# A change to a kernel

A Trainium2 kernel in raw Bass. Each change is traced through the code before it is run; then its result is given, and at the end why.

## The kernel

This version passes the check below. Parts that the changes do not touch are left out, as marked.

~~~python
from contextlib import ExitStack
import concourse.bass as bass
from concourse import mybir
ALU = mybir.AluOpType
ACT = mybir.ActivationFunctionType
F32 = mybir.dt.float32
BF16 = mybir.dt.bfloat16
I32 = mybir.dt.int32
AX = mybir.AxisListType.X
P = 128
CREDIT = 2
DEEP = 4
EPS = 1e-5
DROPPED = -1e30
def wait_all(eng, passed, *waits):
    for sem, value in waits:
        eng.wait_ge(sem, value)
    eng.sem_inc(passed, 1)
class Steps:
    def __init__(self, eng, sem, base, passed=None):
        self.eng, self.sem, self.base, self.n, self.passed = eng, sem, base, 0, passed
    def then(self, ins):
        ins.then_inc(self.sem, 1)
        self.n += 1
        if self.passed is not None:
            wait_all(self.eng, self.passed, (self.sem, self.base + self.n))
        else:
            self.eng.wait_ge(self.sem, self.base + self.n)
def spread(ap, shape):
    return ap.to_broadcast(shape)
class Net:
    def __init__(self, nc, ctx, t, B, S, D):
        self.nc, self.t, self.B, self.S, self.D = nc, t, B, S, D
        self.T = S // P
        self.H = ctx.enter_context(nc.sbuf_tensor("H", [P, B, self.T, D], F32))
        self.ident = ctx.enter_context(nc.sbuf_tensor("ident", [P, P], F32))
        self.used = []
    def semaphore(self, ctx, name):
        sem = ctx.enter_context(self.nc.semaphore(name))
# ... lines 40 to 48 left out
def centre_and_variance(nc, st, x, total, centred, square, shape):
    D = shape[-1]
    st.then(nc.vector.reduce_sum(total, x, axis=AX))
    st.then(nc.vector.scalar_tensor_tensor(centred, total.unsqueeze(2).to_broadcast(shape), -1.0 / D, x,
                                           ALU.mult, ALU.add))
    st.then(nc.vector.tensor_tensor(square, centred, centred, ALU.mult))
    return nc.vector.reduce_sum(total, square, axis=AX)
def token_stage(net, X):
    nc, t, B, S, D, T = net.nc, net.t, net.B, net.S, net.D, net.T
    PAIRS = B // 2
    N = 2 * S
    NT = 2 * T
    NK = 4
    KW = t["tok_W"].shape[0]
    SHAPE = [P, NT, D]
    LN_STEPS = 3
    with ExitStack() as ctx:
        def sb(name, shape, dt=F32):
            return ctx.enter_context(nc.sbuf_tensor(name, shape, dt))
        def sem(name):
            return net.semaphore(ctx, name)
# ... lines 70 to 81 left out
        affine = sb("affine", [P, 4, D])
        half = sb("half", [P, NT])
        ids = [sb(f"ids{k}", [P, NK, N], I32) for k in range(2)]
        hot = [sb(f"hot{k}", [P, NK, N], BF16) for k in range(2)]
        total = sb("total", [P, NT])
        rstd = sb("rstd", [P, NT])
        cen = sb("cen", SHAPE)
        sq = sb("sq", SHAPE)
# ... lines 90 to 92 left out
        loaded = sem("loaded")
        set_up = sem("set_up")
# ... lines 95 to 102 left out
        dve_step = sem("dve_step")
        var_ready = sem("var_ready")
        pool_step = sem("pool_step")
        pool_passed, dve_passed = sem("pool_passed"), sem("dve_passed")
        rstd_ready = sem("rstd_ready")
# ... lines 108 to 230 left out
def mamba_stage(net, X, layer):
    nc, t, B, S, D, T = net.nc, net.t, net.B, net.S, net.D, net.T
    NC, NS = t["m_A_log"].shape[2:4]
    R = t["m_dtproj_w"].shape[1]
    BC = 2 * NS
    DT0 = 3 * BC
    L = layer
    with ExitStack() as ctx:
        def sb(name, shape, dt=F32):
            return ctx.enter_context(nc.sbuf_tensor(f"m{L}_{name}", shape, dt))
        def sem(name):
            return net.semaphore(ctx, f"m{L}_{name}")
        def bank(name):
            return ctx.enter_context(nc.psum_tensor(f"m{L}_{name}", [P, S], F32))
# ... lines 245 to 256 left out
        pick = sb("pick", [DT0, BC, P], BF16)
        pick_row = sb("pick_row", [DT0, BC])
        half = sb("half", [P, T])
        sq = sb("sq", [P, T, D])
        ssq = sb("ssq", [P, T])
        rstd = sb("rstd", [P, T])
        xn = sb("xn", [P, T, 2, D])
        xT = sb("xT", [P, S + 3])
        u = [sb(f"u{k}", [P, NC, S]) for k in range(2)]
        gate = [sb(f"gate{k}", [P, NC, S]) for k in range(2)]
        dt = [sb(f"dt{k}", [P, NC, S]) for k in range(2)]
        dtu = [sb(f"dtu{k}", [P, NC, S]) for k in range(2)]
        parts = [sb(f"parts{k}", [DT0, S], BF16) for k in range(2)]
# ... lines 270 to 288 left out
        loaded, pads, w_step, weights_ready = sem("loaded"), sem("pads"), sem("w_step"), sem("weights_ready")
        decay_ready = sem("decay_ready")
        sq_ready, ssq_ready, var_eps, rstd_ready = sem("sq_ready"), sem("ssq_ready"), sem("var_eps"), sem("rstd_ready")
        xn_ready, xT_ps_ready, xT_ready = sem("xn_ready"), sem("xT_ps_ready"), sem("xT_ready")
# ... lines 293 to 302 left out
        pool_passed = sem("pool_passed")
# ... lines 304 to 312 left out
        LOADS = 12
# ... lines 314 to 316 left out
        def _(sp):
# ... lines 318 to 331 left out
        def _(pool):
# ... lines 333 to 365 left out
            def first():
# ... lines 367 to 387 left out
        def _(act):
# ... lines 389 to 401 left out
            def activate(r, k):
                for j in range(2 * NC):
# ... lines 404 to 408 left out
                    bias = conv_b[:, j:j + 1] if j < NC else 0.0
# ... lines 410 to 451 left out
            def first():
# ... lines 453 to 481 left out
        def _(dve):
# ... lines 483 to 499 left out
            def normalise(r):
                dve.wait_ge(rstd_ready, r + 1)
                dve.wait_ge(xT_ps_ready, r)
                shape = [P, T, 2, D]
# ... lines 504 to 546 left out
            def first():
# ... lines 548 to 579 left out
        def _(pe):
# ... lines 581 to 583 left out
            def transpose(r):
                pe.wait_ge(xn_ready, r + 1)
                pe.wait_ge(dt_ps_read, r * NC)
                for m in range(T):
                    last = nc.tensor.transpose(W0[:, m * P:(m + 1) * P], xn[:, m].rearrange("p a d -> p (a d)"), net.ident[:])
                last.then_inc(xT_ps_ready, 1)
# ... lines 590 to 647 left out
            def first():
# ... lines 649 to 688 left out
def mamba_end_stage(net, X):
    nc, t, B, S, D, T = net.nc, net.t, net.B, net.S, net.D, net.T
    G = 4 if B % 4 == 0 else 2
    SHAPE = [P, G * T, D]
    with ExitStack() as ctx:
        def sb(name, shape, dt=F32):
            return ctx.enter_context(nc.sbuf_tensor(f"e_{name}", shape, dt))
        affine = sb("affine", [P, 3, D])
        half = sb("half", [P, G * T])
        total = sb("total", [P, G * T])
        rstd = sb("rstd", [P, G * T])
        sq = sb("sq", SHAPE)
        v = sb("v", SHAPE)
        cen = sb("cen", SHAPE)
        loaded = net.semaphore(ctx, "e_loaded")
        set_up = net.semaphore(ctx, "e_set_up")
        dve_step = net.semaphore(ctx, "e_dve_step")
        var_ready = net.semaphore(ctx, "e_var_ready")
        pool_step = net.semaphore(ctx, "e_pool_step")
        pool_passed = net.semaphore(ctx, "e_pool_passed")
        rstd_ready = net.semaphore(ctx, "e_rstd_ready")
        block = ctx.enter_context(nc.Block())
        @block.sync
        def _(sp):
            for k, name in enumerate(("normf_w", "post_g", "post_b")):
                sp.dma_start(affine[:, k, :], t[name].partition_broadcast(P)).then_inc(loaded, 16)
        @block.gpsimd
        def _(pool):
            nc.gpsimd.memset(half[:], -0.5).then_inc(set_up, 1)
            pool.wait_ge(set_up, 1)
            with pool.Fori(0, 2 * (B // G)) as i:
                wait_all(pool, pool_passed, (var_ready, i + 1))
                st = Steps(pool, pool_step, i)
                st.then(nc.gpsimd.tensor_scalar(rstd[:], total[:], 1.0 / D, EPS, ALU.mult, ALU.add))
                nc.gpsimd.tensor_tensor(rstd[:], rstd[:], half[:], ALU.pow).then_inc(rstd_ready, 1)
        @block.vector
        def _(dve):
            dve.wait_ge(loaded, 48)
            STEPS = 9
            def vec(k):
                return affine[:, k, :].unsqueeze(1).to_broadcast(SHAPE)
            with dve.Fori(0, B // G) as i:
                x = X[:, bass.ds(i * G, G)].rearrange("p b t d -> p (b t) d")
                h = net.H[:, bass.ds(i * G, G)].rearrange("p b t d -> p (b t) d")
                r = rstd[:].unsqueeze(2).to_broadcast(SHAPE)
                st = Steps(dve, dve_step, i * STEPS)
                st.then(nc.vector.tensor_tensor(sq[:], x, x, ALU.mult))
                nc.vector.reduce_sum(total[:], sq[:], axis=AX).then_inc(var_ready, 1)
                dve.wait_ge(rstd_ready, i * 2 + 1)
                st.then(nc.vector.tensor_tensor(v[:], x, r, ALU.mult))
                st.then(nc.vector.tensor_tensor(v[:], v[:], vec(0), ALU.mult))
                centre_and_variance(nc, st, v[:], total[:], cen[:], sq[:], SHAPE).then_inc(var_ready, 1)
                dve.wait_ge(rstd_ready, i * 2 + 2)
                st.then(nc.vector.tensor_tensor(v[:], cen[:], r, ALU.mult))
                st.then(nc.vector.tensor_tensor(v[:], v[:], vec(1), ALU.mult))
# ... lines 744 to 969 stand in the diff
        def sb(n, shape, dt=F32):
            return ctx.enter_context(nc.sbuf_tensor(f"a_{n}", shape, dt))
        def sem(n):
            return net.semaphore(ctx, f"a_{n}")
        def ps(n, shape):
            return ctx.enter_context(nc.psum_tensor(f"a_{n}", shape, F32))
        wq = sb("wq", [D + 1, D])
# ... lines 977 to 981 left out
        half = sb("half", [P, T])
        total = sb("total", [P, T])
        rstd = sb("rstd", [P, T])
        cen = sb("cen", [P, T, D])
        sq = sb("sq", [P, T, D])
        xn = sb("xn", [P, T, D])
        xT = sb("xT", [D + 1, S])
# ... lines 989 to 1000 left out
        loaded, set_up, wvo_ps_ready, wvo_ready = sem("loaded"), sem("set_up"), sem("wvo_ps_ready"), sem("wvo_ready")
        dve_step, var_ready, pool_step, rstd_ready = sem("dve_step"), sem("var_ready"), sem("pool_step"), sem("rstd_ready")
        xn_ready, xT_ps_ready, xT_ready = sem("xn_ready"), sem("xT_ps_ready"), sem("xT_ready")
# ... lines 1004 to 1006 left out
        sT_ready, p_ready, o_ready, row_done = sem("sT_ready"), sem("p_ready"), sem("o_ready"), sem("row_done")
        pool_passed, pe_passed = sem("pool_passed"), sem("pe_passed")
        block = ctx.enter_context(nc.Block())
        LOADS = 6
        @block.sync
        def _(sp):
# ... lines 1013 to 1016 left out
            sp.dma_start(bo[:], t["a_bo"].partition_broadcast(P)).then_inc(loaded, 16)
            sp.dma_start(wvo[:, D:D + 2], t["a_first"]).then_inc(loaded, 16)
        @block.gpsimd
        def _(pool):
            nc.gpsimd.memset(half[:], -0.5).then_inc(set_up, 1)
            nc.gpsimd.memset(xT[:], 1.0).then_inc(set_up, 1)
            nc.gpsimd.memset(kT[:], 1.0).then_inc(set_up, 1)
            nc.gpsimd.memset(v[:], 1.0).then_inc(set_up, 1)
            pool.wait_ge(set_up, 4)
            with pool.Fori(0, B) as i:
                wait_all(pool, pool_passed, (var_ready, i + 1))
                st = Steps(pool, pool_step, i)
                st.then(nc.gpsimd.tensor_scalar(rstd[:], total[:], 1.0 / D, EPS, ALU.mult, ALU.add))
                nc.gpsimd.tensor_tensor(rstd[:], rstd[:], half[:], ALU.pow).then_inc(rstd_ready, 1)
        @block.scalar
        def _(act):
            act.wait_ge(set_up, 4)
            act.wait_ge(loaded, 16 * LOADS)
            act.wait_ge(wvo_ps_ready, 1)
            nc.scalar.copy(wvo[:, 0:D], ring[0][0:D + 1, 0:D]).then_inc(wvo_ready, 1)
            with act.Fori(0, B) as r:
                act.wait_ge(xT_ps_ready, r + 1)
                nc.scalar.copy(xT[0:D, :], ring[0][0:D, :]).then_inc(xT_ready, 1)
# ... lines 1040 to 1042 left out
                nc.scalar.copy(kT[0:D, :], ring[0][0:D, :]).then_inc(qk_copied, 1)
                act.wait_ge(v_ps_ready, r + 1)
                act.wait_ge(o_ready, r)
                nc.scalar.copy(v[:, :, 0:D], v_ps[:, :, 0:D]).then_inc(v_ready, 1)
                act.wait_ge(max_ps_ready, r + 1)
                nc.scalar.mul(qT[D:D + 1, :], ring[0][D:D + 1, :], -1.0).then_inc(max_ready, 1)
                for m in range(T):
                    act.wait_ge(sT_ready, r * T + (m + 1))
                    nc.scalar.activation(pT[m][:], ring[(m + 1) % 2][:], ACT.Exp).then_inc(p_ready, 1)
        @block.vector
        def _(dve):
            dve.wait_ge(loaded, 16 * LOADS)
            full = [P, T, D]
            STEPS = 3 + 2 + 3
            with dve.Fori(0, B) as r:
                st = Steps(dve, dve_step, r * STEPS)
                h = net.H[:, bass.ds(r, 1)].rearrange("p a t d -> p (a t) d")
                centre_and_variance(nc, st, h, total[:], cen[:], sq[:], full).then_inc(var_ready, 1)
                dve.wait_ge(rstd_ready, r + 1)
                nc.vector.tensor_tensor(xn[:], cen[:], rstd[:].unsqueeze(2).to_broadcast(full), ALU.mult).then_inc(xn_ready, 1)
# ... lines 1063 to 1076 left out
        def _(pe):
# ... lines 1078 to 1081 left out
            with pe.Fori(0, B) as r:
# ... lines 1083 to 1107 left out
                pe.wait_ge(row_done, r * 2)
# ... lines 1109 to 1113 left out
def tower(nc, t, out, stages=5):
    B, S, D = out.shape
    with ExitStack() as ctx:
        net = Net(nc, ctx, t, B, S, D)
        with nc.sbuf_tensor("X", [P, B, S // P, D], F32) as X:
# ... lines 1119 to 1136 left out
        else:
            with nc.semaphore("dbg") as dbg, nc.Block() as block:
                @block.sync
                def _(sp):
                    sp.dma_start(out.rearrange("b (t p) d -> p b t d", p=P), net.H[:]).then_inc(dbg, 16)
                    sp.wait_ge(dbg, 16)
def lay_out(i):
    import numpy as np
    def c(*a, axis=0):
        return np.concatenate([np.asarray(x) for x in a], axis)
# ... lines 1147 to 1152 left out
    D = W.shape[0]
    tables = [("et", 0, 0, 0), ("fc", 0, 16, 64), ("sc", 1, 0, 0), ("of", 2, 0, 0), ("tt", 3, 0, 0), ("rc", 3, 16, 64)]
    E = np.zeros((33, 4, P), np.float32)
# ... lines 1156 to 1162 left out
    E[32, 0, 0:64] = 1
    b = np.zeros((1, 4, D), np.float32)
    b[0, 0] = a["L0_tok_b"]
    t |= {"tok_E": E, "tok_W": Wt, "tok_b": b, "vocab": ids, "tok_gamma": a["L0_tok_gamma"], "tok_beta": a["L0_tok_beta"],
# ... lines 1167 to 1169 left out
    NL, _, E2 = inw.shape
    NC = E2 // 2 // P
    def channels(x):
        return np.ascontiguousarray(x.reshape(NL, NC, P, *x.shape[2:]).swapaxes(1, 2))
    xp = a["L0_attn_xproj_w"]
    R, NS = a["L0_attn_dtproj_w"].shape[2], a["L0_attn_A_log"].shape[2]
    bc = xp[:, R:]
    rows = c(bc, bc, bc, xp[:, :R], axis=1).transpose(0, 2, 1)
    t |= {"m_in_w": c(inw, inw, axis=1), "m_norm_w": c(a["L0_attn_norm_w"], a["L0_attn_norm_w"], axis=1)[:, :, None],
          "m_conv_w": a["L0_attn_conv_w"][:, :, 0, :].transpose(0, 2, 1), "m_conv_b": channels(a["L0_attn_conv_b"]),
          "m_xproj_w": channels(rows), "m_dtproj_w": a["L0_attn_dtproj_w"].transpose(0, 2, 1),
          "m_dtproj_b": channels(a["L0_attn_dtproj_b"]), "m_A_log": channels(a["L0_attn_A_log"]),
          "m_D": channels(a["L0_attn_D_param"]), "m_out_w": channels(a["L0_attn_outproj_w"].transpose(0, 2, 1))}
# ... lines 1183 to 1192 stand in the diff
    experts("f1", a["L1_ffn_w1"].transpose(0, 2, 1), a["L1_ffn_b1"], a["L1_ffn_w2"], a["L1_ffn_b2"],
            a["L1_ffn_gate_w"], a["L1_ffn_gate_b"])
    t |= {"f1_gamma": a["L1_ffn_gamma"], "f1_beta": a["L1_ffn_beta"]}
    wq, wk, bq, bk = a["L1_attn_Wq"], a["L1_attn_Wk"], a["L1_attn_bq"], a["L1_attn_bk"]
    t |= {"a_wq": c(wq.T, bq[None]), "a_wk": c(wk.T, bk[None]), "a_wv": c(a["L1_attn_Wv"], a["L1_attn_bv"][:, None], axis=1),
          "a_wo": a["L1_attn_Wo"].T, "a_bo": a["L1_attn_bo"],
          "a_first": c(c(wq[0:1].T, bq[None, 0:1]), c(wk[0:1].T, bk[None, 0:1]), axis=1)}
    return {k: np.ascontiguousarray(v) for k, v in t.items()}
def kernel(**inputs):
# ... lines 1202 to 1206 left out
    t = {k: nc.dram_tensor(f"in_{k}", v.shape, mybir.dt.from_np(v.dtype), kind="ExternalInput").ap() for k, v in arrays.items()}
    B, S = inputs["x"].shape
    D = inputs["L0_tok_W"].shape[0]
    out = nc.dram_tensor("out", (B, S, D), F32, kind="ExternalOutput").ap()
    tower(nc, t, out)
    return _run(nc, [{f"in_{k}": v for k, v in arrays.items()}], core_ids=[0]).results[0]["out"]
~~~

## The check

Each version is built for the chip and then run in the instruction-level simulator with its race detector on. The run must end, and the outputs must be finite and agree with the reference within bounds. A version can fail by a data race, a semaphore race, a deadlock, NaN or inf, wrong values, a read of memory that it has not written, or a refusal by the build. The simulator fills memory that was never written with NaN and refuses most reads of bytes that still belong to an earlier tile. The race detector takes semaphore waits and drains, with what follows from them, as order. Queue order serves between TensorE's matmuls and transposes, except in the row-tile case below; on another engine it does not order a compute instruction's write after an earlier compute instruction's read, whatever the distance. It also counts as data races, when nothing orders them, two engines on one PSUM bank and 32-partition quadrant, reads included; two matmuls from different row tiles of one tiling mode into one bank and quadrant; and two Pool instructions in which different Q7 cores both read or both write the same 16 partitions, the cores being counted from each operand's start partition. A wait on an engine's compute instruction covers its earlier compute instructions. Most reads of SBUF or PSUM bytes last written under another tensor's name are refused, padding included.

## Change 1, to the kernel above

~~~diff
--- before.py
+++ after.py
@@ -744,226 +744,381 @@
                 st.then(nc.vector.tensor_tensor(v[:], v[:], vec(2), ALU.add))
                 nc.vector.tensor_tensor(h, h, v[:], ALU.add)
                 assert st.n == STEPS
+AT_E = {'centre': 0, 'variance': 1, 'take': 3, 'xn': 3, 'turn_x': 5, 'turn_x2': 1, 'gates': 7, 'best': 8, 'second': 9,
+        'softmax': 10, 'parts': 12, 'turn_weights': 13, 'turn_y': 2}
+AT_A = {'yT': 1, 'xT': 5, 'xT2': 6, 'exp': 10, 'combT': 14}
 def experts_stage(net, name, final_out):
     nc, t, B, S, D, T = net.nc, net.t, net.B, net.S, net.D, net.T
     E = t[f"{name}_gate"].shape[1]
     J = t[f"{name}_w1"].shape[1]
     PER = J // E
-    EG = 2
+    LAG = 2
+    RING = 4
+    PARTS = 3 * E
+    final = final_out is not None
     with ExitStack() as ctx:
         def sb(n, shape, dt=F32):
             return ctx.enter_context(nc.sbuf_tensor(f"{name}_{n}", shape, dt))
         def sem(n):
             return net.semaphore(ctx, f"{name}_{n}")
-        def ps(n, shape):
-            return ctx.enter_context(nc.psum_tensor(f"{name}_{n}", shape, F32))
-        w1 = sb("w1s", [D + 1, J, P])
+        def bank(n):
+            return ctx.enter_context(nc.psum_tensor(f"{name}_{n}", [P, S], F32))
+        w1 = [sb(f"w1s{k}", [2 * D, J, P], BF16) for k in range(3)]
+        w1_whole = sb("w1_whole", [2 * D, J, P])
+        b1 = sb("b1s", [P, J])
         w2 = sb("w2s", [P, J, D])
-        b2 = sb("b2s", [E, D])
-        w_gate = sb("w_gate", [D + 1, E])
+        b2 = sb("b2s", [PARTS, D])
+        w_gate = [sb(f"w_gate{k}", [2 * D, E], BF16) for k in range(3)]
+        w_gate_whole = sb("w_gate_whole", [2 * D, E])
+        gate_b = sb("gate_b", [P, E])
         order = sb("order", [P, E])
         affine = sb("affine", [P, 2, D])
+        pick_row = sb("pick_row", [PARTS, E])
+        pick = sb("pick", [PARTS, E, P], BF16)
+        ident16 = sb("ident16", [P, P], BF16)
         half = sb("half", [P, T])
-        total = sb("total", [P, T])
-        rstd = sb("rstd", [P, T])
-        cen = sb("cen", [P, T, D])
-        sq = sb("sq", [P, T, D])
+        total, rstd = sb("total", [P, T]), sb("rstd", [P, T])
+        cen, sq = sb("cen", [P, T, D]), sb("sq", [P, T, D])
         xn = [sb(f"xn{k}", [P, T, D]) for k in range(2)]
-        xT = sb("xT", [D + 1, S])
+        x_rest = sb("x_rest", [P, T, D])
+        x_parts = sb("x_parts", [P, 2, T, 2, D], BF16)
+        xT = [sb(f"xT{k}", [2 * D, 2, S], BF16) for k in range(2)]
         g = sb("g", [P, T, E])
         best = sb("best", [P, 4, T])
         mark = [sb(f"mark{k}", [P, T, E]) for k in range(4)]
         prob = sb("prob", [P, 4, T])
         comb = sb("comb", [P, T, E])
-        combT = sb("combT", [E, S])
-        hid = [sb(f"hid{k}", [P, S]) for k in range(2)]
-        weighted = sb("weighted", [P, EG * T, D])
-        acc = [sb(f"acc{k}", [P, T, D]) for k in range(2)]
-        tr = ps("tr", [P, S])
-        small = ps("small", [P, T, E])
-        h_ps = [ps(f"h_ps{k}", [P, S]) for k in range(2)]
-        y_ps = [ps(f"y_ps{k}", [P, EG * T, D]) for k in range(2)]
-        b_ps = ps("b_ps", [P, T, D])
-        ct_ps = ps("ct_ps", [P, S])
-        loaded, set_up = sem("loaded"), sem("set_up")
-        dve_step, var_ready, pool_step, rstd_ready = sem("dve_step"), sem("var_ready"), sem("pool_step"), sem("rstd_ready")
-        xn_ready, xT_ps_ready, xT_ready, gates_ready = sem("xn_ready"), sem("xT_ps_ready"), sem("xT_ready"), sem("gates_ready")
-        diff_ready, exp_ready = sem("diff_ready"), sem("exp_ready")
-        comb_ready, combT_ps_ready, combT_ready, b_ready = sem("comb_ready"), sem("combT_ps_ready"), sem("combT_ready"), sem("b_ready")
-        hid_ps_ready, hid_ready, hid_used = sem("hid_ps_ready"), sem("hid_ready"), sem("hid_used")
-        y_ready, y_taken, row_done = sem("y_ready"), sem("y_taken"), sem("row_done")
+        parts = sb("parts", [P, T, 3, E], BF16)
+        combT16 = [sb(f"combT16_{k}", [PARTS, S], BF16) for k in range(2)]
+        combT = [sb(f"combT{k}", [PARTS, S]) for k in range(2)]
+        hid = [sb(f"hid{k}", [P, S]) for k in range(RING)]
+        relu = [sb(f"relu{k}", [P, S]) for k in range(2)]
+        yT = sb("yT", [D, S])
+        joined = sb("joined", [P, T, D])
+        total2, rstd2 = sb("total2", [P, T]), sb("rstd2", [P, T])
+        cen2, sq2 = sb("cen2", [P, T, D]), sb("sq2", [P, T, D])
+        result = [sb(f"result{k}", [P, T, D]) for k in range(2)]
+        h_ps = [bank(f"h_ps{k}") for k in range(2)]
+        c_ps = [bank(f"c_ps{k}") for k in range(2)]
+        y_ps = [bank(f"y_ps{k}") for k in range(2)]
+        front_ps, back_ps = bank("front_ps"), bank("back_ps")
+        loaded, set_up, made = sem("loaded"), sem("set_up"), sem("made")
+        front_step, back_step, pool_step = sem("front_step"), sem("back_step"), sem("pool_step")
+        var_ready, rstd_ready, xn_ready = sem("var_ready"), sem("rstd_ready"), sem("xn_ready")
+        xT_ps_ready, xT_ready, gates_ready = sem("xT_ps_ready"), sem("xT_ready"), sem("gates_ready")
+        diff_ready, exp_ready, parts_ready = sem("diff_ready"), sem("exp_ready"), sem("parts_ready")
+        combT_ps_ready, combT_ready = sem("combT_ps_ready"), sem("combT_ready")
+        relu_ready = sem("relu_ready")
+        h_ready, hid_ready = sem("h_ready"), sem("hid_ready")
+        y_ready, yT_ready, back_ready, back_taken = sem("y_ready"), sem("yT_ready"), sem("back_ready"), sem("back_taken")
+        var2_ready, row_done = sem("var2_ready"), sem("row_done")
         stored = [sem(f"stored{k}") for k in range(2)]
-        pool_passed, pe_passed = sem("pool_passed"), sem("pe_passed")
+        pool_passed, pe_passed, dve_passed = sem("pool_passed"), sem("pe_passed"), sem("dve_passed")
         block = ctx.enter_context(nc.Block())
-        GROUPS = E // EG
-        NLN = 2 if final_out is not None else 1
-        LOADS = 5 + 2 * (final_out is not None)
+        LOADS = 7 + 2 * final
+        full, small = [P, T, D], [P, T, E]
+        POOL_STEPS = 1 + (1 + 1 + 3) * final
+        MADE = 4 + 2 * 5
+        FRONT_STEPS = 3 + 5 + 4 + 4 + 4 + 3 + 3 + 4
+        BACK_STEPS = 4
+        def row_of_H(r):
+            return net.H[:, bass.ds(r, 1)].rearrange("p a t d -> p (a t) d")
         @block.sync
         def _(sp):
-            sp.dma_start(w1[:], t[f"{name}_w1"]).then_inc(loaded, 16)
+            sp.dma_start(w1_whole[:], t[f"{name}_w1"]).then_inc(loaded, 16)
+            sp.dma_start(b1[:], t[f"{name}_b1"]).then_inc(loaded, 16)
             sp.dma_start(w2[:], t[f"{name}_w2"]).then_inc(loaded, 16)
             sp.dma_start(b2[:], t[f"{name}_b2"]).then_inc(loaded, 16)
-            sp.dma_start(w_gate[:], t[f"{name}_gate"]).then_inc(loaded, 16)
+            sp.dma_start(w_gate_whole[:], t[f"{name}_gate"]).then_inc(loaded, 16)
+            sp.dma_start(gate_b[:], t[f"{name}_gate_b"].partition_broadcast(P)).then_inc(loaded, 16)
             sp.dma_start(order[:], t[f"{name}_order"]).then_inc(loaded, 16)
-            if final_out is not None:
+            if final:
                 sp.dma_start(affine[:, 0, :], t["f1_gamma"].partition_broadcast(P)).then_inc(loaded, 16)
                 sp.dma_start(affine[:, 1, :], t["f1_beta"].partition_broadcast(P)).then_inc(loaded, 16)
                 out = final_out.rearrange("b (t p) d -> b p t d", p=P)
                 with sp.Fori(0, B // 2) as i:
                     for k in range(2):
                         sp.wait_ge(row_done, i * 2 + (k + 1))
-                        sp.dma_start(out[i * 2 + k], acc[k][:]).then_inc(stored[k], 16)
+                        sp.dma_start(out[i * 2 + k], result[k][:]).then_inc(stored[k], 16)
                 for k in range(2):
                     sp.wait_ge(stored[k], 16 * (B // 2))
         @block.gpsimd
         def _(pool):
             nc.gpsimd.memset(half[:], -0.5).then_inc(set_up, 1)
-            nc.gpsimd.memset(xT[:], 1.0).then_inc(set_up, 1)
-            pool.wait_ge(set_up, 2)
-            with pool.Fori(0, NLN * B) as i:
-                wait_all(pool, pool_passed, (var_ready, i + 1))
-                st = Steps(pool, pool_step, i)
+            pool.wait_ge(set_up, 1)
+            pool.wait_ge(loaded, 16 * LOADS)
+            if not final:
+                with pool.Fori(0, B) as r:
+                    wait_all(pool, pool_passed, (var_ready, r + 1))
+                    st = Steps(pool, pool_step, r)
+                    st.then(nc.gpsimd.tensor_scalar(rstd[:], total[:], 1.0 / D, EPS, ALU.mult, ALU.add))
+                    nc.gpsimd.tensor_tensor(rstd[:], rstd[:], half[:], ALU.pow).then_inc(rstd_ready, 1)
+                return
+            def front(r, st):
+                wait_all(pool, pool_passed, (var_ready, r + 1))
                 st.then(nc.gpsimd.tensor_scalar(rstd[:], total[:], 1.0 / D, EPS, ALU.mult, ALU.add))
                 nc.gpsimd.tensor_tensor(rstd[:], rstd[:], half[:], ALU.pow).then_inc(rstd_ready, 1)
+            def back(r, k, first, st):
+                wait_all(pool, pool_passed, (var2_ready, r + 1))
+                st.then(nc.gpsimd.tensor_scalar(rstd2[:], total2[:], 1.0 / D, EPS, ALU.mult, ALU.add))
+                st.then(nc.gpsimd.tensor_tensor(rstd2[:], rstd2[:], half[:], ALU.pow))
+                if not first:
+                    wait_all(pool, pool_passed, (stored[k], 16 * ((r - k) // 2) if isinstance(r, int) else turn[0] * 16))
+                y = result[k]
+                st.then(nc.gpsimd.tensor_tensor(y[:], cen2[:], rstd2[:].unsqueeze(2).to_broadcast(full), ALU.mult))
+                st.then(nc.gpsimd.tensor_tensor(y[:], y[:], affine[:, 0, :].unsqueeze(1).to_broadcast(full), ALU.mult))
+                st.then(nc.gpsimd.tensor_tensor(y[:], y[:], affine[:, 1, :].unsqueeze(1).to_broadcast(full), ALU.add))
+                nc.gpsimd.tensor_tensor(y[:], y[:], row_of_H(r), ALU.add).then_inc(row_done, 1)
+            turn = [0]
+            front(0, Steps(pool, pool_step, 0, pool_passed))
+            front(1, Steps(pool, pool_step, 1, pool_passed))
+            for r in range(2):
+                st = Steps(pool, pool_step, 2 + r * POOL_STEPS, pool_passed)
+                front(r + 2, st)
+                back(r, r, True, st)
+            with pool.Fori(1, B // 2 - 1) as i:
+                turn[0] = i
+                for k in range(2):
+                    st = Steps(pool, pool_step, (i * 2 + k) * POOL_STEPS + 2, pool_passed)
+                    front(i * 2 + (k + 2), st)
+                    back(i * 2 + k, k, False, st)
+            st = Steps(pool, pool_step, (B - 2) * POOL_STEPS + 2, pool_passed)
+            for k in range(2):
+                back(B - 2 + k, k, False, st)
         @block.scalar
         def _(act):
-            act.wait_ge(set_up, 2)
-            act.sem_inc(hid_ready, CREDIT)
-            with act.Fori(0, B) as r:
-                act.wait_ge(xT_ps_ready, r + 1)
-                nc.scalar.copy(xT[0:D, :], tr[0:D, :]).then_inc(xT_ready, 1)
-                act.wait_ge(diff_ready, r + 1)
-                nc.scalar.activation(prob[:, 0, :], prob[:, 0, :], ACT.Exp).then_inc(exp_ready, 1)
-                act.wait_ge(combT_ps_ready, r + 1)
-                nc.scalar.copy(combT[:], ct_ps[0:E, :]).then_inc(combT_ready, 1)
+            act.wait_ge(loaded, 16 * LOADS)
+            def front(r, k, e):
+                if e == AT_A["xT"]:
+                    act.wait_ge(xT_ps_ready, r * 2 + 1)
+                    nc.scalar.copy(xT[k][:, 0, :], front_ps[:]).then_inc(xT_ready, 1)
+                if e == AT_A["xT2"]:
+                    act.wait_ge(xT_ps_ready, r * 2 + 2)
+                    nc.scalar.copy(xT[k][:, 1, :], front_ps[:]).then_inc(xT_ready, 1)
+                if e == AT_A["exp"]:
+                    act.wait_ge(diff_ready, r + 1)
+                    nc.scalar.activation(prob[:, 0, :], prob[:, 0, :], ACT.Exp).then_inc(exp_ready, 1)
+                if e == AT_A["combT"]:
+                    act.wait_ge(combT_ps_ready, r + 1)
+                    nc.scalar.copy(combT16[k][:], front_ps[0:PARTS, :]).then_inc(combT_ready, 1)
+                    nc.scalar.copy(combT[k][:], front_ps[0:PARTS, :]).then_inc(combT_ready, 1)
+            def back(r, k):
+                act.wait_ge(y_ready, r + 1)
+                nc.scalar.copy(yT[:], y_ps[k][0:D, :]).then_inc(yT_ready, 1)
+            def one_row(r, k, number=None):
                 for j in range(J):
-                    act.wait_ge(hid_ps_ready, r * J + (j + 1))
-                    act.wait_ge(hid_used, r * J + (j + 1))
-                    nc.scalar.activation(hid[j % 2][:], h_ps[j % 2][:], ACT.Relu).then_inc(hid_ready, 1)
+                    act.wait_ge(h_ready, r * J + (j + 1))
+                    act.wait_ge(hid_ready, r * J + (j + 1))
+                    nc.scalar.activation(relu[j % 2][:], h_ps[j % 2][:], ACT.Relu, bias=b1[:, j:j + 1]).then_inc(relu_ready, 1)
+                    if j == AT_A["yT"] and number != 0:
+                        back(r - 1, 1 - k)
+                    if number != B - 1:
+                        front(r + 1, 1 - k, j)
+            for j in range(J):
+                front(0, 0, j)
+            one_row(0, 0, 0)
+            one_row(1, 1, 1)
+            with act.Fori(1, B // 2 - 1) as i:
+                for k in range(2):
+                    one_row(i * 2 + k, k)
+            one_row(B - 2, 0, B - 2)
+            one_row(B - 1, 1, B - 1)
+            back(B - 1, 1)
         @block.vector
         def _(dve):
             dve.wait_ge(loaded, 16 * LOADS)
-            dve.sem_inc(y_taken, CREDIT)
-            full = [P, T, D]
-            small_shape = [P, T, E]
-            def one_row(r, k, turn):
-                st = Steps(dve, dve_step, r * STEPS)
-                h = net.H[:, bass.ds(r, 1)].rearrange("p a t d -> p (a t) d")
-                centre_and_variance(nc, st, h, total[:], cen[:], sq[:], full).then_inc(var_ready, 1)
-                dve.wait_ge(rstd_ready, r * NLN + 1)
-                nc.vector.tensor_tensor(xn[k][:], cen[:], rstd[:].unsqueeze(2).to_broadcast(full), ALU.mult).then_inc(xn_ready, 1)
-                dve.wait_ge(gates_ready, r + 1)
-                st.then(nc.vector.tensor_copy(g[:], small[:]))
-                rank = order[:].unsqueeze(1).to_broadcast(small_shape)
-                def choose(n):
-                    m, f = best[:, 2 * n, :], best[:, 2 * n + 1, :]
-                    a, b = mark[2 * n], mark[2 * n + 1]
-                    st.then(nc.vector.reduce_max(m, g[:], axis=AX))
-                    st.then(nc.vector.tensor_tensor(a[:], g[:], m.unsqueeze(2).to_broadcast(small_shape), ALU.is_equal))
+            st = Steps(dve, made, 0)
+            st.then(nc.vector.tensor_tensor(pick_row[:], net.ident[0:PARTS, 0:E], net.ident[0:PARTS, E:2 * E], ALU.add))
+            st.then(nc.vector.tensor_tensor(pick_row[:], pick_row[:], net.ident[0:PARTS, 2 * E:3 * E], ALU.add))
+            st.then(nc.vector.tensor_copy(pick[:], pick_row[:].unsqueeze(2).to_broadcast([PARTS, E, P])))
+            st.then(nc.vector.tensor_copy(ident16[:], net.ident[:]))
+            for whole, part in ((w1_whole, w1), (w_gate_whole, w_gate)):
+                st.then(nc.vector.tensor_copy(part[0][:], whole[:]))
+                st.then(nc.vector.tensor_copy(part[2][:], whole[:]))
+                st.then(nc.vector.tensor_tensor(whole[:], whole[:], part[0][:], ALU.subtract))
+                st.then(nc.vector.tensor_copy(part[1][:], whole[:]))
+                st.then(nc.vector.tensor_tensor(part[2][0:D], whole[0:D], part[1][0:D], ALU.subtract))
+            assert st.n == MADE
+            dve.sem_inc(hid_ready, LAG)
+            def front(r, k, n, st):
+                a, f, b, c = mark
+                first, found, second, found2 = (best[:, m, :] for m in range(4))
+                if n == AT_E["centre"]:
+                    h = row_of_H(r)
+                    st.then(nc.vector.reduce_sum(total[:], h, axis=AX))
+                    st.then(nc.vector.scalar_tensor_tensor(cen[:], total[:].unsqueeze(2).to_broadcast(full), -1.0 / D, h,
+                                                           ALU.mult, ALU.add))
+                if n == AT_E["variance"]:
+                    st.then(nc.vector.tensor_tensor(sq[:], cen[:], cen[:], ALU.mult))
+                    nc.vector.reduce_sum(total[:], sq[:], axis=AX).then_inc(var_ready, 1)
+                if n == AT_E["xn"]:
+                    dve.wait_ge(rstd_ready, r + 1)
+                    if final and not (isinstance(r, int) and r < 2):
+                        dve.wait_ge(back_taken, r - 1)
+                    st.then(nc.vector.tensor_tensor(xn[k][:], cen[:], rstd[:].unsqueeze(2).to_broadcast(full), ALU.mult))
+                    st.then(nc.vector.tensor_copy(x_parts[:, 0, :, 0, :], xn[k][:]))
+                    st.then(nc.vector.tensor_tensor(x_rest[:], xn[k][:], x_parts[:, 0, :, 0, :], ALU.subtract))
+                if n == AT_E["xn"] + 1:
+                    st.then(nc.vector.tensor_copy(x_parts[:, 0, :, 1, :], x_rest[:]))
+                    dve.sem_inc(xn_ready, 1)
+                    st.then(nc.vector.tensor_tensor(x_parts[:, 1, :, 1, :], x_rest[:], x_parts[:, 0, :, 1, :], ALU.subtract))
+                    nc.vector.tensor_copy(x_parts[:, 1, :, 0, :], x_parts[:, 0, :, 0, :]).then_inc(xn_ready, 1)
+                rank = order[:].unsqueeze(1).to_broadcast(small)
+                if n == AT_E["best"]:
+                    dve.wait_ge(gates_ready, r + 1)
+                    st.then(nc.vector.tensor_tensor(g[:], front_ps[:, 0:T * E].rearrange("p (t e) -> p t e", t=T),
+                                                    gate_b[:].unsqueeze(1).to_broadcast(small), ALU.add))
+                    st.then(nc.vector.reduce_max(first, g[:], axis=AX))
+                    st.then(nc.vector.tensor_tensor(a[:], g[:], first.unsqueeze(2).to_broadcast(small), ALU.is_equal))
                     st.then(nc.vector.tensor_tensor(a[:], a[:], rank, ALU.mult))
-                    st.then(nc.vector.reduce_max(f, a[:], axis=AX))
-                    st.then(nc.vector.tensor_tensor(b[:], a[:], f.unsqueeze(2).to_broadcast(small_shape), ALU.is_equal))
-                choose(0)
-                st.then(nc.vector.scalar_tensor_tensor(g[:], mark[1][:], DROPPED, g[:], ALU.mult, ALU.add))
-                choose(1)
-                nc.vector.tensor_tensor(prob[:, 0, :], best[:, 2, :], best[:, 0, :], ALU.subtract).then_inc(diff_ready, 1)
-                dve.wait_ge(exp_ready, r + 1)
-                st.then(nc.vector.tensor_scalar(prob[:, 1, :], prob[:, 0, :], 1.0, None, ALU.add))
-                st.then(nc.vector.reciprocal(prob[:, 2, :], prob[:, 1, :]))
-                st.then(nc.vector.tensor_tensor(prob[:, 3, :], prob[:, 0, :], prob[:, 2, :], ALU.mult))
-                p1 = prob[:, 2, :].unsqueeze(2).to_broadcast(small_shape)
-                p2 = prob[:, 3, :].unsqueeze(2).to_broadcast(small_shape)
-                st.then(nc.vector.tensor_tensor(mark[1][:], mark[1][:], p1, ALU.mult))
-                st.then(nc.vector.tensor_tensor(mark[3][:], mark[3][:], p2, ALU.mult))
-                st.then(nc.vector.tensor_tensor(comb[:], mark[1][:], mark[3][:], ALU.add))
-                dve.sem_inc(comb_ready, 1)
-                a = acc[k]
-                dve.wait_ge(b_ready, r + 1)
-                if final_out is not None and not (isinstance(r, int) and r < 2):
-                    dve.wait_ge(stored[k], turn * 16)
-                st.then(nc.vector.tensor_copy(a[:], b_ps[:]))
-                if final_out is not None:
-                    st.then(nc.vector.tensor_tensor(a[:], a[:], xn[k][:], ALU.add))
-                for q in range(GROUPS):
-                    dve.wait_ge(y_ready, r * GROUPS + (q + 1))
-                    shape = [P, T, D]
-                    for e in range(EG):
-                        c = comb[:, :, q * EG + e].unsqueeze(2).to_broadcast(shape)
-                        last = nc.vector.tensor_tensor(weighted[:, e * T:(e + 1) * T, :], y_ps[q % 2][:, e * T:(e + 1) * T, :], c,
-                                                       ALU.mult)
-                    last.then_inc(y_taken, 1)
-                    dve.wait_ge(y_taken, r * GROUPS + (q + 1 + CREDIT))
-                    for e in range(EG):
-                        st.then(nc.vector.tensor_tensor(a[:], a[:], weighted[:, e * T:(e + 1) * T, :], ALU.add))
-                if final_out is None:
-                    nc.vector.tensor_tensor(h, h, a[:], ALU.add).then_inc(row_done, 1)
-                else:
-                    centre_and_variance(nc, st, a[:], total[:], cen[:], sq[:], full).then_inc(var_ready, 1)
-                    dve.wait_ge(rstd_ready, r * NLN + 2)
-                    st.then(nc.vector.tensor_tensor(a[:], cen[:], rstd[:].unsqueeze(2).to_broadcast(full), ALU.mult))
-                    st.then(nc.vector.tensor_tensor(a[:], a[:], affine[:, 0, :].unsqueeze(1).to_broadcast(full), ALU.mult))
-                    st.then(nc.vector.tensor_tensor(a[:], a[:], affine[:, 1, :].unsqueeze(1).to_broadcast(full), ALU.add))
-                    nc.vector.tensor_tensor(a[:], a[:], h, ALU.add).then_inc(row_done, 1)
-                assert st.n == STEPS, st.n
-            STEPS = 3 + 1 + 5 + 1 + 5 + 6 + 1 + E + (final_out is not None) * (1 + 3 + 3)
-            for k in range(2):
-                one_row(k, k, 0)
-            if B > 2:
-                with dve.Fori(1, B // 2) as i:
-                    for k in range(2):
-                        one_row(i * 2 + k, k, i)
+                if n == AT_E["best"] + 1:
+                    st.then(nc.vector.reduce_max(found, a[:], axis=AX))
+                    st.then(nc.vector.tensor_tensor(f[:], a[:], found.unsqueeze(2).to_broadcast(small), ALU.is_equal))
+                    st.then(nc.vector.scalar_tensor_tensor(g[:], f[:], DROPPED, g[:], ALU.mult, ALU.add))
+                    st.then(nc.vector.reduce_max(second, g[:], axis=AX))
+                if n == AT_E["second"]:
+                    nc.vector.tensor_tensor(prob[:, 0, :], second, first, ALU.subtract).then_inc(diff_ready, 1)
+                    st.then(nc.vector.tensor_tensor(b[:], g[:], second.unsqueeze(2).to_broadcast(small), ALU.is_equal))
+                    st.then(nc.vector.tensor_tensor(b[:], b[:], rank, ALU.mult))
+                    st.then(nc.vector.reduce_max(found2, b[:], axis=AX))
+                    st.then(nc.vector.tensor_tensor(c[:], b[:], found2.unsqueeze(2).to_broadcast(small), ALU.is_equal))
+                if n == AT_E["softmax"]:
+                    dve.wait_ge(exp_ready, r + 1)
+                    st.then(nc.vector.tensor_scalar(prob[:, 1, :], prob[:, 0, :], 1.0, None, ALU.add))
+                    st.then(nc.vector.reciprocal(prob[:, 2, :], prob[:, 1, :]))
+                    st.then(nc.vector.tensor_tensor(prob[:, 3, :], prob[:, 0, :], prob[:, 2, :], ALU.mult))
+                if n == AT_E["softmax"] + 1:
+                    st.then(nc.vector.tensor_tensor(f[:], f[:], prob[:, 2, :].unsqueeze(2).to_broadcast(small), ALU.mult))
+                    st.then(nc.vector.tensor_tensor(c[:], c[:], prob[:, 3, :].unsqueeze(2).to_broadcast(small), ALU.mult))
+                    st.then(nc.vector.tensor_tensor(comb[:], f[:], c[:], ALU.add))
+                if n == AT_E["parts"]:
+                    st.then(nc.vector.tensor_copy(parts[:, :, 0, :], comb[:]))
+                    st.then(nc.vector.tensor_tensor(comb[:], comb[:], parts[:, :, 0, :], ALU.subtract))
+                    st.then(nc.vector.tensor_copy(parts[:, :, 1, :], comb[:]))
+                    st.then(nc.vector.tensor_tensor(parts[:, :, 2, :], comb[:], parts[:, :, 1, :], ALU.subtract))
+                    dve.sem_inc(parts_ready, 1)
+            def back(r, k, n, st, first):
+                if n == AT_E["take"]:
+                    dve.wait_ge(back_ready, r + 1)
+                    y = back_ps[:, 0:T * D].rearrange("p (t d) -> p t d", t=T)
+                    if not final:
+                        nc.vector.tensor_tensor(row_of_H(r), row_of_H(r), y, ALU.add).then_inc(back_taken, 1)
+                    else:
+                        nc.vector.tensor_tensor(joined[:], xn[k][:], y, ALU.add).then_inc(back_taken, 1)
+                if final and n == AT_E["take"] + 1:
+                    dve.wait_ge(back_taken, r + 1)
+                    if not first:
+                        dve.wait_ge(row_done, r)
+                    st.then(nc.vector.reduce_sum(total2[:], joined[:], axis=AX))
+                    st.then(nc.vector.scalar_tensor_tensor(cen2[:], total2[:].unsqueeze(2).to_broadcast(full), -1.0 / D, joined[:],
+                                                           ALU.mult, ALU.add))
+                if final and n == AT_E["take"] + 2:
+                    st.then(nc.vector.tensor_tensor(sq2[:], cen2[:], cen2[:], ALU.mult))
+                    st.then(nc.vector.reduce_sum(total2[:], sq2[:], axis=AX))
+                    dve.sem_inc(var2_ready, 1)
+            def one_row(r, k, number=None):
+                ahead = Steps(dve, front_step, (r + 1) * FRONT_STEPS)
+                done = Steps(dve, back_step, (r - 1) * BACK_STEPS)
+                for j in range(J):
+                    dve.wait_ge(relu_ready, r * J + (j + 1))
+                    nc.vector.tensor_tensor(hid[j % RING][:], relu[j % 2][:], c_ps[(j // PER) % 2][:], ALU.mult).then_inc(hid_ready, 1)
+                    if number != 0:
+                        back(r - 1, 1 - k, j, done, number == 1)
+                    if number != B - 1:
+                        front(r + 1, 1 - k, j, ahead)
+            st = Steps(dve, front_step, 0)
+            for j in range(J):
+                front(0, 0, j, st)
+            assert st.n == FRONT_STEPS, st.n
+            one_row(0, 0, 0)
+            one_row(1, 1, 1)
+            with dve.Fori(1, B // 2 - 1) as i:
+                for k in range(2):
+                    one_row(i * 2 + k, k)
+            one_row(B - 2, 0, B - 2)
+            one_row(B - 1, 1, B - 1)
+            st = Steps(dve, back_step, (B - 1) * BACK_STEPS)
+            for j in range(J):
+                back(B - 1, 1, j, st, False)
         @block.tensor
         def _(pe):
             pe.wait_ge(loaded, 16 * LOADS)
-            pe.wait_ge(set_up, 2)
-            pe.sem_inc(hid_used, CREDIT)
-            def one_row(r, k):
-                wait_all(pe, pe_passed, (xn_ready, r + 1))
-                for m in range(T):
-                    last = nc.tensor.transpose(tr[0:D, m * P:(m + 1) * P], xn[k][:, m, :], net.ident[:])
-                last.then_inc(xT_ps_ready, 1)
-                pe.wait_ge(xT_ready, r + 1)
-                for m in range(T):
-                    last = nc.tensor.matmul(small[:, m, :], xT[:, m * P:(m + 1) * P], w_gate[:], start=True, stop=True)
-                last.then_inc(gates_ready, 1)
-                wait_all(pe, pe_passed, (comb_ready, r + 1))
-                for m in range(T):
-                    last = nc.tensor.transpose(ct_ps[0:E, m * P:(m + 1) * P], comb[:, m, :], net.ident[:])
-                last.then_inc(combT_ps_ready, 1)
-                pe.wait_ge(combT_ready, r + 1)
-                for m in range(T):
-                    last = nc.tensor.matmul(b_ps[:, m, :], combT[:, m * P:(m + 1) * P], b2[:], start=True, stop=True)
-                last.then_inc(b_ready, 1)
-                def hidden(j):
+            pe.wait_ge(made, MADE)
+            def front(r, k, n):
+                for p in range(2):
+                    if n == AT_E["turn_x"] + p * AT_E["turn_x2"]:
+                        if isinstance(r, int) and r == 0 and p == 0:
+                            wait_all(pe, pe_passed, (xn_ready, 1))
+                        elif p == 0:
+                            wait_all(pe, pe_passed, (combT_ready, r * 2), (xn_ready, r * 2 + 1))
+                        else:
+                            wait_all(pe, pe_passed, (xT_ready, r * 2 + 1), (xn_ready, r * 2 + 2))
+                        for m in range(T):
+                            last = nc.tensor.matmul(front_ps[:, m * P:(m + 1) * P], x_parts[:, p, m].rearrange("p a d -> p (a d)"),
+                                                    ident16[:], start=True, stop=True)
+                        last.then_inc(xT_ps_ready, 1)
+                if n == AT_E["gates"]:
+                    pe.wait_ge(xT_ready, r * 2 + 2)
+                    for m in range(T):
+                        for p in range(3):
+                            last = nc.tensor.matmul(front_ps[:, m * E:(m + 1) * E], xT[k][:, p // 2, m * P:(m + 1) * P], w_gate[p][:],
+                                                    start=(p == 0), stop=(p == 2))
+                    last.then_inc(gates_ready, 1)
+                if n == AT_E["turn_weights"]:
+                    wait_all(pe, pe_passed, (parts_ready, r + 1))
+                    for m in range(T):
+                        last = nc.tensor.matmul(front_ps[0:PARTS, m * P:(m + 1) * P], parts[:, m].rearrange("p a e -> p (a e)"),
+                                                ident16[:], start=True, stop=True)
+                    last.then_inc(combT_ps_ready, 1)
+            def back(r, k, n, first):
+                if n == AT_E["turn_y"]:
+                    if first:
+                        wait_all(pe, pe_passed, (yT_ready, r + 1))
+                    else:
+                        wait_all(pe, pe_passed, (back_taken, r), (yT_ready, r + 1))
+                    for m in range(T):
+                        last = nc.tensor.transpose(back_ps[:, m * D:(m + 1) * D], yT[:, m * P:(m + 1) * P], net.ident[0:D, 0:D])
+                    last.then_inc(back_ready, 1)
+            def down(r, k, j, first):
+                y = y_ps[k][0:D, :]
+                if j == 0:
+                    if not first:
+                        wait_all(pe, pe_passed, (yT_ready, r - 1))
+                    nc.tensor.matmul(y, b2[:], combT[k][:], start=True, stop=False)
+                last = nc.tensor.matmul(y, w2[:, j, :], hid[j % RING][:], start=False, stop=(j == J - 1))
+                if j == J - 1:
+                    last.then_inc(y_ready, 1)
+            def one_row(r, k, number=None):
+                pe.wait_ge(combT_ready, r * 2 + 2)
+                for j in range(J):
                     pe.wait_ge(hid_ready, r * J + (j + 1))
-                    nc.tensor.matmul(h_ps[j % 2][:], w1[:, j, :], xT[:], start=True, stop=True).then_inc(hid_ps_ready, 1)
-                def down(j):
-                    e = j // PER
-                    q = e // EG
-                    pe.wait_ge(hid_ready, r * J + (j + 1 + CREDIT))
-                    if j % (PER * EG) == 0:
-                        pe.wait_ge(y_taken, r * GROUPS + (q + 1))
-                    for m in range(T):
-                        if PER == 1:
-                            last = nc.tensor.matmul(y_ps[q % 2][:, (e % EG) * T + m, :], hid[j % 2][:, m * P:(m + 1) * P], w2[:, j, :],
-                                                    start=True, stop=True)
-                        else:
-                            last = nc.tensor.matmul(y_ps[q % 2][:, (e % EG) * T + m, :], hid[j % 2][:, m * P:(m + 1) * P], w2[:, j, :],
-                                                    start=(j % PER == 0 and m == 0 and e % EG == 0),
-                                                    stop=(j % PER == PER - 1 and m == T - 1 and e % EG == EG - 1),
-                                                    skip_group_check=True)
-                    last.then_inc(hid_used, 1)
-                    if (j + 1) % (PER * EG) == 0:
-                        pe.wait_ge(hid_used, r * J + (j + 1 + CREDIT))
-                        pe.sem_inc(y_ready, 1)
-                hidden(0)
-                for j in range(J):
-                    if j + 1 < J:
-                        hidden(j + 1)
-                    down(j)
-            with pe.Fori(0, B // 2) as i:
+                    if j % PER == 0:
+                        nc.tensor.matmul(c_ps[(j // PER) % 2][:], pick[:, j // PER, :], combT16[k][:], start=True, stop=True)
+                    for p in range(3):
+                        last = nc.tensor.matmul(h_ps[j % 2][:], w1[p][:, j, :], xT[k][:, p // 2, :], start=(p == 0), stop=(p == 2))
+                    last.then_inc(h_ready, 1)
+                    if j >= LAG:
+                        down(r, k, j - LAG, number in (0, 1))
+                    elif number != 0:
+                        down(r - 1, 1 - k, j - LAG + J, False)
+                    if number != 0:
+                        back(r - 1, 1 - k, j, number == 1)
+                    if number != B - 1:
+                        front(r + 1, 1 - k, j)
+            for j in range(J):
+                front(0, 0, j)
+            one_row(0, 0, 0)
+            one_row(1, 1, 1)
+            with pe.Fori(1, B // 2 - 1) as i:
                 for k in range(2):
                     one_row(i * 2 + k, k)
+            one_row(B - 2, 0, B - 2)
+            one_row(B - 1, 1, B - 1)
+            for j in range(LAG):
+                pe.wait_ge(hid_ready, B * J + (j + 1))
+                down(B - 1, 1, j - LAG + J, False)
+            for j in range(J):
+                back(B - 1, 1, j, False)
 def attention_stage(net):
     nc, t, B, S, D, T = net.nc, net.t, net.B, net.S, net.D, net.T
     with ExitStack() as ctx:
@@ -1183,10 +1338,12 @@
     def experts(name, w1, b1, w2, b2, gate, gate_b):
         E, H, D = w1.shape
         J = E * H // P
-        t[f"{name}_w1"] = c(w1.reshape(J * P, D).T, b1.reshape(1, J * P)).reshape(D + 1, J, P)
+        t[f"{name}_w1"] = np.tile(w1.reshape(J * P, D).T, (2, 1)).reshape(2 * D, J, P)
+        t[f"{name}_b1"] = b1.reshape(J, P).T
         t[f"{name}_w2"] = w2.reshape(J, P, D).transpose(1, 0, 2)
-        t[f"{name}_b2"] = b2
-        t[f"{name}_gate"] = c(gate, gate_b[None])
+        t[f"{name}_b2"] = np.tile(b2, (3, 1))
+        t[f"{name}_gate"] = np.tile(gate, (2, 1))
+        t[f"{name}_gate_b"] = gate_b
         t[f"{name}_order"] = np.tile(np.arange(E, 0, -1, dtype=np.float32), (P, 1))
     experts("f0", a["L0_ffn_W1"], a["L0_ffn_b1"], a["L0_ffn_W2"].transpose(0, 2, 1), a["L0_ffn_b2"],
             a["L0_ffn_Wg"].T, a["L0_ffn_bg"])
~~~

### Trace

1. Hunks in order.
 - New tables `AT_E` and `AT_A` of step numbers.
 - `experts_stage` tiles: bf16 `w1`, `w_gate`, `x_parts`, `xT`, `parts`, `pick`, `ident16`, `combT16`; a `hid` ring of 4, `relu`, `yT`, `joined`, second LayerNorm buffers, `result`.
 - PSUM: `h_ps`×2, `c_ps`×2, `y_ps`×2, `front_ps`, `back_ps`. New semaphores.
 - Rewritten bodies: sync, Pool, Activation, Vector, Tensor.
 - `lay_out`: doubled `w1` and gate, tripled `b2`, separate `b1` and `gate_b`.

2. Shapes. `xT` takes all 128 partitions of `front_ps` into `[2 * D, 2, S]`, so D = 64; one bank is `[P, S]` F32, so S = 512 and T = 4. Eight banks of 2 KiB are asked for, and the Trainium skill's PSUM page gives eight. `AT_A["combT"]` = 14 needs J ≥ 15; J = 16 is taken, with E = 8 giving PARTS = 24 and PER = 2. The actual H is not printed. The SBUF total cannot be formed because B is not shown.

3. Loads. Seven DMAs, plus two when final, match `LOADS = 7 + 2 * final`. All four compute engines wait for `16 * LOADS`, so no partial count is trusted. `b1.reshape(J, P).T` is `[P, J]`, as its tile; `np.tile(b2, (3, 1))` is `[24, D]`.

4. Does the bf16 split keep the value? `part[0]` is the high part on both halves, `part[1]` the middle part. `part[2]` holds high in rows 64–127 and `whole - part[1]`, the low part, in rows 0–63. `x_parts[:, 0]` is (high, middle) and `x_parts[:, 1]` is (high, low). With `p // 2` choosing 0, 0, 1, the products are xh·wh + xm·wh, xh·wm + xm·wm, xh·wl + xl·wh. This is close to fp32. Step count: 4 + 2·5 = 14 = `MADE`.

5. Front step count: centre 2, variance 1, xn 3 + 2, best 4 + 4, second 4, softmax 3 + 3, parts 4. The sum is 30, equal to `FRONT_STEPS` (3+5+4+4+4+3+3+4). Note that `best + 1` and `second` are both 9; the code runs them in that order, so `second` is reduced before `diff`.

6. Ring counts. `dve.sem_inc(hid_ready, LAG)` starts at 2. Before j, Activation and Tensor wait for `r * J + (j + 1)`, that is, hid j−2 done.
 - `relu[j % 2]` and `h_ps[j % 2]` were last used at j−2: closed.
 - `c_ps[(j // 2) % 2]` at j = 4 was last read by hid 1; the wait gives hid 2: closed.
 - `hid[j % 4]` at j = 4 overwrites what `down` 0 reads. That matmul was issued at iteration 2, before the h group of iteration 4, and `relu_ready` follows `h_ready` of 4. The check lets a wait cover earlier instructions: closed.

7. Last trips of a row. At j = 1 of row r, Tensor waits for r·16+2, which is the last hid of row r−1, and `down(r - 1, ..., 15)` raises `y_ready`. Activation's `back` at j = 1 waits for y_ready ≥ r. Tensor's `turn_y` at j = 2 waits for `yT_ready` r, and Vector's take at 3 for `back_ready` r. After the last row, `B * J + (j + 1)` is exactly hid J−2+j of row B−1.

8. Could `y_ps[k]` be restarted while being read? `down(r, k, 0)` waits `yT_ready >= r - 1`, so row r−2 has been copied. Rows 0 and 1 skip it on fresh banks. The group starts with K = 24 (`b2`) and continues with K = 128, both from row 0, so no different row tiles of one mode meet. `first_mm` sets the bits of all 512 columns, as the PSUM page requires for the later adds.

9. One bank `front_ps` serves four uses.
 - Transposed x part 0: waits `combT_ready` r·2, so both copies of the earlier row are done.
 - Part 1: waits `xT_ready` r·2+1. Gates: waits r·2+2.
 - Vector's read of `g` waits `gates_ready`; `turn_weights` waits `parts_ready`, later on Vector than that read.
 - Activation's two `combT` copies wait `combT_ps_ready`.
 No two engines meet there. The gate groups restart the bank's bits per m, but each earlier group is already complete.

10. Deadlock across iterations? Tensor at j = 5 waits xn from Vector's iteration 4, which needs only h4. Tensor at 7 needs Activation's iteration 6, which needs h6. Vector at 10 needs Activation's Exp at 10, which needs h10 and Vector's 9. Tensor at 13 needs Vector's 12; Activation at 14 needs Tensor's 13. Every wait points backwards. The prologue runs the same order without h.

11. Vector hazards.
 - `xn[k]` for row r overwrites row r−2's; `back_taken >= r - 1` closes it, and `back` precedes `front` in the iteration, so row 2 does not wait on itself.
 - `x_parts` is rewritten only after `gates_ready`, which follows both transposes.
 - The copy raising `xn_ready` has no own step wait, but the next row's `sem_inc` comes after `gates_ready`, so the increments cannot swap.
 - `prob[:, 0]`, `first` and `second` are covered by `exp_ready`.
 - `parts` is rewritten after `relu_ready` of the next row, which follows `combT_ready`.

12. Is `xT` or `combT` overwritten early on Activation? At row r, iteration 5, it writes `xT[1 - k]`, last read by row r−1's h groups; `h_ready` of row r has been awaited. `combT[1 - k]` was last read in row r−1. `yT` is rewritten after `y_ready`, which Tensor raises after the previous `turn_y`.

13. Pool, final. Steps: 1 + 5 = 6 = `POOL_STEPS`; bases 0, 1, then 2 + 6r; the last two backs share a base and count on to 10. Order front(r+2), back(r): front(r+2) needs variance from one_row(r+1), and back(r) needs `var2_ready` from that same row at j = 5. Vector at j = 3 needs only the front. `stored[k]` waits 16·i, and 16·(B−2)/2 at the end, matching earlier stores. `cen2` and `total2` wait `row_done >= r`, which needs back(r−1), placed before front(r+2): no cycle.

14. Operands. Each Vector instruction has at most one PSUM input (`c_ps`, `front_ps` or `back_ps`); Pool touches no PSUM. bf16 matmuls pair bf16 with bf16, and `combT`/`b2`/`w2` are F32. `pick_row` gives 1 where p mod 8 equals e, matching `(a e)`. Writing c·relu before `w2` equals the old weighting afterwards; the residual arithmetic is unchanged.

15. Weighing. No fault appears. The riskiest access is the `hid` ring rewrite, closed by `hid_ready`, `h_ready`, `relu_ready` and queue order; the unseen quantities are J, E, B and the SBUF total. A pass is forecast.

Verdict before the run: it passes the check (chance of passing: 79 in 100).

### Result

The version passed the check.

## Why change 1 passed

A near version failed with a data race:

~~~text
RaceCondition: Single-core race (core 0)
WRITE(f1_total2) without proper synchronization with prior op READ(f1_total2) which is Pool instruction #1936, but this WRITE is only synchronized with Pool instructions through #1935.
Prior Instruction I-9087 :  PL TensorScalarPtr out=[dt.float32@f1_rstd2_set:[[4, 128], [1, 4]]] in=[dt.float32@f1_total2_set:[[4, 128], [1, 4]], 0.015625, 0.00001] op0=AluOpType.mult reverse0=False op1=AluOpType.add reverse1=False apply_transpose=False is_tensor_scalar_addr=False is_scalar_tensor_tensor=False is_tensor_tensor_scan=False negate_second_output=False  update:S[f1_pool_step]++1
[cut]
~~~

From that version to this one:

~~~diff
--- before.py
+++ after.py
@@ -1008,7 +1008,7 @@
                 if final and n == AT_E["take"] + 1:
                     dve.wait_ge(back_taken, r + 1)
-                    st.then(nc.vector.reduce_sum(total2[:], joined[:], axis=AX))
                     if not first:
                         dve.wait_ge(row_done, r)
+                    st.then(nc.vector.reduce_sum(total2[:], joined[:], axis=AX))
                     st.then(nc.vector.scalar_tensor_tensor(cen2[:], total2[:].unsqueeze(2).to_broadcast(full), -1.0 / D, joined[:],
                                                            ALU.mult, ALU.add))
~~~

The easiest place to break is the reuse of `total2` across rows in the final stage. Vector writes it for row r, and Pool reads it for row r−1 in `tensor_scalar(rstd2[:], total2[:], ...)`. `var2_ready` orders Pool's read after Vector's write. It does nothing to hold the next row's write back until that read is done.

What holds it is `dve.wait_ge(row_done, r)`, placed before `st.then(nc.vector.reduce_sum(total2[:], joined[:], axis=AX))`. Pool raises `row_done` on the last instruction of `back`, after that read. Row 0 skips the wait because no earlier read exists.

The near version had the same wait one instruction later, between the `reduce_sum` and the write of `cen2`. Its message names the pair on Pool's side: the read is Pool instruction #1936, I-9087, and the `f1_total2` write is ordered with Pool only through #1935. Likely #1935 is the `pow` that raises `rstd_ready`. By the code Pool runs it in `front(B - 1)`, just before `back(B - 3)`, and Vector waits for it a whole row earlier, at j = 3 of `one_row(B - 2)`. `one_row(B - 1)` calls no `front`, so there only `row_done` can order the write of `total2`; in earlier rows the `rstd_ready` wait at j = 3 is for a Pool instruction that already follows the previous read.

The deciding rule comes from the message and the check: two engines' accesses to the same bytes, at least one of them a write, need an order from semaphore waits or drains, also for a write after a read. The Trainium skill's overview likewise calls unsynced concurrent access a real hazard.

On a chip. No chip run of this version is shown, and a pass in the simulator leaves that open.

The trace in hindsight. Step 13 decided it: "`cen2` and `total2` wait `row_done >= r`", with the placement showing no cycle. That is the line the near version misplaced, though step 15 ranked the `hid` ring as riskiest.

Step 10 is false in "which needs only h4". By iteration 4 Vector has also waited on `relu_ready`, `rstd_ready`, `back_ready` and, in the final stage from `one_row(2)` on, `row_done`. These waits also point backwards, so its conclusion stands.

Step 2's J = 16 and E = 8 were guesses; steps 3, 6, 7, 8 and 14 use them, and no printed line settles them. Its D = 64 and T = 4 agree with the message's 0.015625 and `[1, 4]`. The counts 14, 30, 6 and 10 recount correctly. The pass settles the unformed SBUF total and the build's acceptance of the operands.

To carry over. When a change software-pipelines rows over a single-buffered statistic shared by two engines, check that the wait for the consumer's previous read stands before the first write of every buffer it protects, not just before the last.
